# A change to a kernel

A Trainium2 kernel in raw Bass. Each change is traced through the code before it is run; then its result is given, and at the end why.

## The inputs

The reference program's inputs, by name, type and shape:

~~~text
x: float32 [4, 1024, 256]
ctx_1024: float32 [4, 77, 256]
fside_Bx16xSxS2_0: float32 [4, 16, 1024, 77]
L0_xattn_Wq: float32 [256, 256]
L0_xattn_bq: float32 [256]
L0_xattn_Wk: float32 [256, 256]
L0_xattn_bk: float32 [256]
L0_xattn_Wv: float32 [256, 256]
L0_xattn_bv: float32 [256]
L0_xattn_W1: float32 [256, 256]
L0_xattn_b1: float32 [256]
L0_xattn_W2: float32 [256, 256]
L0_xattn_b2: float32 [256]
L0_xattn_W3: float32 [256, 256]
L0_xattn_b3: float32 [256]
L0_xattn_gamma: float32 [1]
L1_xattn_wq: float32 [256, 1024]
L1_xattn_bq: float32 [1024]
L1_xattn_wk: float32 [256, 1024]
L1_xattn_bk: float32 [1024]
L1_xattn_wv: float32 [256, 1024]
L1_xattn_bv: float32 [1024]
L1_xattn_wo: float32 [1024, 256]
L1_xattn_bo: float32 [256]
L1_xattn_ln_g: float32 [256]
L1_xattn_ln_b: float32 [256]
~~~

## The kernel

This version passes the check below. Parts that the changes do not touch are left out, as marked.

~~~python
from contextlib import ExitStack
import concourse.bass as bass
from concourse import mybir
F32 = mybir.dt.float32
F32R = mybir.dt.float32r
ALU = mybir.AluOpType
ACT = mybir.ActivationFunctionType
AX = mybir.AxisListType
P = 128
NB, SEQ, D = 4, 1024, 256
KEYS, HEADS, DK = 77, 16, 64
DC = D // P
TILES = SEQ // P
GROUP = 4
GROUPS = TILES // GROUP
PAIRS = HEADS // 2
HK = HEADS * KEYS
HKP = -(-HK // P) * P
CH = HKP // P
PW = 2 * KEYS
AK = NB * KEYS
BANK = 512
# ... lines 23 to 26 left out
HALVES = [(0, HEADS // 2), (HEADS // 2, HEADS)]
SLOTS = 4
YSLOTS = 4
VSTRIDE = P + PW
VWIDTH = P + PAIRS * VSTRIDE
SCALE = DK ** -0.5
EPS = 1e-6
# ... lines 34 to 39 stand in the diff
R_BV0, R_B1, R_B2, R_B3, R_LNG, R_LNB = range(6)
def build(nc, x, xT, cT, fside, wq0, wk0T, wv0T, w1T, w2T, w3T, wqT, wk, wv, wo, cols, rows, bo, gamma, ident_in, out):
    x_v = x.rearrange("(b g i p) d -> p b g i d", b=NB, g=GROUPS, i=GROUP)
# ... lines 43 to 45 left out
    with ExitStack() as ctx:
        def sb(name, shape, dt=F32):
            return ctx.enter_context(nc.sbuf_tensor(name, shape, dt))
        def sem(name):
            return ctx.enter_context(nc.semaphore(name))
        wqT_sb = sb("wqT_sb", [P, PAIRS, D])
        wo_sb = sb("wo_sb", [P, PAIRS, D])
        kh_all = sb("kh_all", [P, PAIRS, AK])
        vh_all = sb("vh_all", [P, PAIRS, AK])
        bq_rep = sb("bq_rep", [P, PAIRS, P])
        m_all = sb("m_all", [P, DC, (NB - 1) * KEYS + P])
        rb0 = sb("rb0", [P, AK])
        vvs_hi = sb("vvs_hi", [P, NB * BANK], F32R)
        vvs_lo = sb("vvs_lo", [P, NB * BANK], F32R)
        ln_gb = sb("ln_gb", [P, 2, D])
        ident = sb("ident", [P, P])
        cols_sb = sb("cols_sb", [P, NCOLS])
        small = sb("small", [P, 8])
        bk8 = sb("bk8", [P, PAIRS])
        bo_sb = sb("bo_sb", [1, D])
        sel_h0 = sb("sel_h0", [1, P])
        blk_k = sb("blk_k", [P, PAIRS * PW])
# ... lines 68 to 73 left out
        fs = sb("fs", [P, SLOTS * HKP])
# ... lines 75 to 83 left out
        work = sb("work", [P, (YSLOTS + 4) * D])
# ... lines 85 to 92 left out
        rsum0 = sb("rsum0", [P, TILES])
        stats = sb("stats", [P, 6])
# ... lines 95 to 108 stand in the diff
        bias_rows = blk_k[:, 0:4 * D].rearrange("p (r d) -> p r d", r=4)
        bq0_rep = rb1[:, DC * AK:DC * AK + DC * P].rearrange("p (c n) -> p c n", c=DC)
        ps = [ctx.enter_context(nc.psum_tensor(f"bank{i}", [P, BANK], F32)) for i in range(8)]
# ... lines 112 to 126 stand in the diff
        scores_filled, pT_filled, out_filled = (sem(n) for n in ("scores_filled", "pT_filled", "out_filled"))
        blk_k_ready, g_hi_ready, exp0_done, aT_hi_ready = (sem(n) for n in ("blk_k_ready", "g_hi_ready", "exp0_done", "aT_hi_ready"))
        tanh_ready, x1T_hi_ready, vo_hi_ready, pT_hi_ready, exp_done = (sem(n) for n in ("tanh_ready", "x1T_hi_ready", "vo_hi_ready", "pT_hi_ready", "exp_done"))
        blk_v_ready, e_biased, negmax0_ready, rsum0_ready, g_lo_ready = (sem(n) for n in ("blk_v_ready", "e_biased", "negmax0_ready", "rsum0_ready", "g_lo_ready"))
        rb1_ready, aT_lo_ready, gated, x1T_lo_ready, vo_lo_ready = (sem(n) for n in ("rb1_ready", "aT_lo_ready", "gated", "x1T_lo_ready", "vo_lo_ready"))
        s_biased, negmax_ready, rsum_ready, pT_lo_ready = (sem(n) for n in ("s_biased", "negmax_ready", "rsum_ready", "pT_lo_ready"))
        y_summed, y_stats, y_meanvar, var_ready, y_normed = (sem(n) for n in ("y_summed", "y_stats", "y_meanvar", "var_ready", "y_normed"))
        attn_ready, x1_ready, f_biased, probs_ready = (sem(n) for n in ("attn_ready", "x1_ready", "f_biased", "probs_ready"))
        rstd_ready, y_scaled, y_final = (sem(n) for n in ("rstd_ready", "y_scaled", "y_final"))
# ... lines 136 to 146 stand in the diff
        block = ctx.enter_context(nc.Block())
        @block.sync
        def _(sp):
            def load_xT(b):
                sp.dma_start(xT_sb[:, :, :], xT_v[:, :, bass.ds(b * SEQ, SEQ)]).then_inc(xT_loaded, 16)
            def load_x(b, g):
                sp.dma_start(xrow[:, g * GROUP * D:(g + 1) * GROUP * D].rearrange("p (i d) -> p i d", i=GROUP),
                             x_v[:, bass.ds(b, 1), g, :, :].rearrange("p b i d -> p (b i) d")).then_inc(x_loaded[g], 16)
            def load_f(b, s):
                sp.dma_start(f_slot(s), f_v[:, bass.ds(b * TILES + s, 1), :].rearrange("p t n -> p (t n)")).then_inc(f_loaded[s % SLOTS], 16)
            def store(b, s):
                sp.wait_ge(y_final, b * TILES + s + 1)
                sp.dma_start(out_v[:, bass.ds(b * TILES + s, 1), :].rearrange("p t n -> p (t n)"),
                             y[:, s % YSLOTS, :]).then_inc(out_stored[s % YSLOTS], 16)
            def batch(b, first, last):
                if not first:
                    store(b - 1, 5)
# ... lines 164 to 170 stand in the diff
                        if s + 2 < TILES:
                            load_f(b, s + 2)
                        elif not last:
                            load_f(b + 1, s + 2 - TILES)
                    elif s + 2 < TILES:
# ... lines 176 to 181 stand in the diff
                    if s >= 3:
                        store(b, s - 3)
                    if s == 6 and not last:
# ... lines 185 to 206 stand in the diff
            batch(NB - 1, False, True)
            for s in (5, 6, 7):
                store(NB - 1, s)
            for i in range(YSLOTS):
                sp.wait_ge(out_stored[i], 16 * NB * TILES // YSLOTS)
        @block.tensor
        def _(pe):
            mm = nc.tensor.matmul
            def three_pass(dst, a_hi, a_lo, b_hi, b_lo, start, stop):
                mm(dst, a_hi, b_hi, start=start, stop=False)
                mm(dst, a_hi, b_lo, start=False, stop=False)
# ... lines 218 to 236 stand in the diff
                        if what == "kT0":
                            ins = mm(dst[:, 0:AK], wk0_sb[:, c, n * P:(n + 1) * P], cT_sb[:, c, :], start=first, stop=last)
# ... lines 239 to 274 left out
            def rb_fill(b, k):
# ... lines 276 to 281 left out
            def attnT(b, g):
                pe.wait_ge(e_biased, b * GROUPS + g + 1)
                pe.wait_ge(attn_ready, b * GROUPS + g + 1)
                for i in range(GROUP):
                    ins = nc.tensor.transpose(L0_BANK[g][:, i * P:(i + 1) * P], attn[:, (g * GROUP + i) * P:(g * GROUP + i + 1) * P], ident[:, :])
                ins.then_inc(attnT_filled, 1)
            def l0_out(b, i):
# ... lines 289 to 297 left out
                three_pass(GATE_BANK[i % NG][:, :], aT_hi[:, i, :], aT_lo[:, i, :], vvs_hi[:, v], vvs_lo[:, v], True, True).then_inc(l0_filled, 1)
            def x1T(b, i, prev):
                pe.wait_ge(x1_ready, b * TILES + i + 1)
                if i >= NX:
# ... lines 302 to 308 stand in the diff
                for c in range(DC):
                    ins = nc.tensor.transpose(X1T_BANK[i % NX][:, c * P:(c + 1) * P], xrow[:, i * D + c * P:i * D + (c + 1) * P], ident[:, :])
                ins.then_inc(x1T_filled, 1)
            def vo_fill(b, n, prev):
# ... lines 313 to 316 left out
                elif n == 1:
                    pe.wait_ge(x1T_lo_ready, (b + 1) * TILES)
# ... lines 319 to 330 left out
            def scores(b, s, k, first_tile_of_batch):
                if k == 0:
                    pe.wait_ge(x1T_lo_ready, b * TILES + s + 1)
# ... lines 334 to 340 stand in the diff
                    pe.wait_ge(s_biased, 3 * (b * TILES + s) - 2 + k)
                a, e = SCORE_COLS[k]
# ... lines 343 to 361 left out
            def pv(b, s, k):
                pe.wait_ge(pT_lo_ready, 3 * (b * TILES + s) + k + 1)
                if k == 0 and s == 0:
                    pe.wait_ge(x1T_lo_ready, (b + 1) * TILES)
# ... lines 366 to 372 left out
            def head(b, prev, cur):
# ... lines 374 to 376 left out
                    energy(b, 1, prev)
                if prev:
# ... lines 379 to 385 stand in the diff
                    pT(b - 1, 6, 2)
                if cur:
                    for n in range(3, 6):
                        g_fill(b, n, prev)
                if prev:
# ... lines 391 to 413 stand in the diff
                            x1T(b, i - X1T_LAG, prev)
            def batch(b, prev):
                head(b, prev, True)
                for s in range(TILES):
# ... lines 418 to 423 stand in the diff
                    pT(b, s - 2, 0)
                    scores(b, s, 0, False)
# ... lines 426 to 428 left out
                    pv(b, s - 2, 0)
                    scores(b, s, 2, False)
# ... lines 431 to 440 stand in the diff
            with pe.Fori(1, NB) as b:
                batch(b, True)
            head(NB, True, False)
# ... lines 444 to 468 stand in the diff
                    act.wait_ge(su_filled, i + 1)
                    if what == "kT0":
                        ins = nc.scalar.activation(kT0[:, n, :], src, ACT.Identity, bias=cols_sb[:, C_BK0 + n:C_BK0 + n + 1])
                    elif what == "kh":
                        if n == 0:
                            act.wait_ge(wsum_ready, 1)
                        ins = nc.scalar.activation(kh_all[:, n, :], src, ACT.Identity, bias=bk8[:, n:n + 1], scale=SCALE)
# ... lines 476 to 487 stand in the diff
                act.wait_ge(g_filled, b * 6 + n + 1)
                copy(g_hi[:, c, a:e], S_BANK[k][:, 0:e - a]).then_inc(g_hi_ready, 1)
            def vo_split(b, n):
                act.wait_ge(vo_filled, b * VO_FILLS + n + 1)
                copy(vo_hi[:, 2 * n:2 * n + 2, :].rearrange("p c n -> p (c n)"), T_BANK[n % 2][:, :]).then_inc(vo_hi_ready, 1)
            def exp0(b, g):
                act.wait_ge(negmax0_ready, b * GROUPS + g + 1)
                for i in range(g * GROUP, (g + 1) * GROUP):
                    e = attn[:, i * P:i * P + KEYS]
                    ins = nc.scalar.activation(e, e, ACT.Exp, bias=negmax0[:, i:i + 1], accum_out=sums0[:, i:i + 1])
                ins.then_inc(exp0_done, 1)
            def aT_split(b, g):
                act.wait_ge(attnT_filled, b * GROUPS + g + 1)
                copy(aT_hi[:, g * GROUP:(g + 1) * GROUP, :].rearrange("p i n -> p (i n)"), L0_BANK[g][:, :]).then_inc(aT_hi_ready, 1)
# ... lines 502 to 506 left out
            def x1T_split(b, i):
                act.wait_ge(x1T_filled, b * TILES + i + 1)
                copy(x1T_hi[:, i, :], X1T_BANK[i % NX][:, 0:D]).then_inc(x1T_hi_ready, 1)
            def pT_split(b, s, k):
                c0, c1 = PT_FILLS[k]
                act.wait_ge(pT_filled, 3 * (b * TILES + s) + k + 1)
                copy(pt_hi[:, c0:c1, :].rearrange("p c n -> p (c n)"), T_BANK[PT_BANK[k]][:, 0:(c1 - c0) * P]).then_inc(pT_hi_ready, 1)
            def exp(b, s, h0, h1):
                if h0 == 0:
                    act.wait_ge(negmax_ready, b * TILES + s + 1)
                for h in range(h0, h1):
                    e = f_slot(s, h * KEYS, (h + 1) * KEYS)
                    ins = nc.scalar.activation(e, e, ACT.Exp, bias=negmax[:, s % 2, h:h + 1], accum_out=sums[:, s % 2, h:h + 1])
# ... lines 520 to 529 stand in the diff
                    for n in range(3):
# ... lines 531 to 551 stand in the diff
                        if i >= X1T_LAG:
                            x1T_split(b, i - X1T_LAG)
# ... lines 554 to 568 stand in the diff
                    pT_split(b, s - 2, 1)
                    exp(b, s - 1, 2, 5)
# ... lines 571 to 577 stand in the diff
                batch(b, True)
            head(NB, True, False)
        @block.vector
# ... lines 581 to 601 stand in the diff
                        ins = v.tensor_scalar(vT0[:, n, :], src, cols_sb[:, C_BV0 + n:C_BV0 + n + 1], None, ALU.add)
                    elif what == "vh":
                        ins = v.tensor_scalar(vh_all[:, n, :], src, cols_sb[:, C_BV1 + n:C_BV1 + n + 1], None, ALU.add)
# ... lines 605 to 621 stand in the diff
                view = blk_v[:, P:].rearrange("p (r n) -> p r n", r=PAIRS)
                v.tensor_copy(view[0:DK, :, 0:KEYS], vh_all[0:DK, :, bass.ds(b * KEYS, KEYS)])
                v.tensor_copy(view[DK:P, :, KEYS:PW], vh_all[DK:P, :, bass.ds(b * KEYS, KEYS)]).then_inc(blk_v_ready, 1)
            def energy(b, g):
                e = attn[:, g * GROUP * P:(g + 1) * GROUP * P].rearrange("p (i n) -> p i n", i=GROUP)[:, :, 0:KEYS]
                dve.wait_ge(energy_filled, b * GROUPS + g + 1)
                v.tensor_tensor(e, L0_BANK[g][:, :].rearrange("p (i n) -> p i n", i=GROUP)[:, :, 0:KEYS],
                                rb0[:, bass.ds(b * KEYS, KEYS)].unsqueeze(1).broadcast_to([P, GROUP, KEYS]), ALU.add).then_inc(e_biased, 1)
                dve.wait_ge(e_biased, b * GROUPS + g + 1)
                v.tensor_reduce(negmax0[:, g * GROUP:(g + 1) * GROUP], e, AX.X, ALU.max, negate=True).then_inc(negmax0_ready, 1)
            def rsum0_of(b, g):
                dve.wait_ge(exp0_done, b * GROUPS + g + 1)
                v.reciprocal(rsum0[:, g * GROUP:(g + 1) * GROUP], sums0[:, g * GROUP:(g + 1) * GROUP]).then_inc(rsum0_ready, 1)
# ... lines 635 to 639 left out
            def rb_copy(b, k, prev):
                a, e = SCORE_COLS[k]
                if k == 0 and prev:
                    dve.wait_ge(f_biased, b * TILES)
                dve.wait_ge(rb_filled, 3 * b + k + 1)
                v.tensor_scalar(rb1[:, a:e], S_BANK[k][:, 0:e - a], 0.5, None, ALU.mult).then_inc(rb1_ready, 1)
            def aT_split(b, g):
                dve.wait_ge(aT_hi_ready, b * GROUPS + g + 1)
                sl = slice(g * GROUP, (g + 1) * GROUP)
                v.tensor_tensor(aT_lo[:, sl, :].rearrange("p i n -> p (i n)"), L0_BANK[g][:, :],
                                aT_hi[:, sl, :].rearrange("p i n -> p (i n)"), ALU.subtract).then_inc(aT_lo_ready, 1)
            def gate(b, i, prev):
                dve.wait_ge(tanh_ready, b * TILES + i + 1)
                if i >= 2 or prev:
                    dve.wait_ge(x1_ready, b * TILES + i - 1)
                v.scalar_tensor_tensor(out=o_sb[:, i % 2, :], in0=th[:, i % 2, :], scalar=1.0, in1=GATE_BANK[i % NG][:, 0:D],
                                       op0=ALU.add, op1=ALU.mult).then_inc(gated, 1)
# ... lines 657 to 659 left out
            def vo_split(b, n):
                dve.wait_ge(vo_hi_ready, b * VO_FILLS + n + 1)
                v.tensor_tensor(vo_lo[:, 2 * n:2 * n + 2, :].rearrange("p c n -> p (c n)"), T_BANK[n % 2][:, :],
                                vo_hi[:, 2 * n:2 * n + 2, :].rearrange("p c n -> p (c n)"), ALU.subtract).then_inc(vo_lo_ready, 1)
# ... lines 664 to 670 left out
            def s_max(b, s):
                dve.wait_ge(s_biased, 3 * (b * TILES + s + 1))
                v.tensor_reduce(negmax[:, s % 2, :], f_slot(s).rearrange("p (h n) -> p h n", h=HEADS), AX.X, ALU.max,
                                negate=True).then_inc(negmax_ready, 1)
            def recip(b, s, half):
                h0, h1 = HALVES[half]
                dve.wait_ge(exp_done, 2 * (b * TILES + s) + half + 1)
                v.reciprocal(rsum[:, s % 2, h0:h1], sums[:, s % 2, h0:h1]).then_inc(rsum_ready, 1)
            def pT_split(b, s, k):
                c0, c1 = PT_FILLS[k]
                dve.wait_ge(pT_hi_ready, 3 * (b * TILES + s) + k + 1)
                v.tensor_tensor(pt_lo[:, c0:c1, :].rearrange("p c n -> p (c n)"), T_BANK[PT_BANK[k]][:, 0:(c1 - c0) * P],
                                pt_hi[:, c0:c1, :].rearrange("p c n -> p (c n)"), ALU.subtract).then_inc(pT_lo_ready, 1)
            def ln_stats(b, s, may_be_first):
# ... lines 685 to 688 left out
                yt = y[:, s % YSLOTS, :]
# ... lines 690 to 696 stand in the diff
                v.tensor_scalar(var_eps[:, s % YSLOTS:s % YSLOTS + 1], meanvar[:, s % YSLOTS, 1:2], EPS, None, ALU.add).then_inc(var_ready, 1)
            def ln_norm(b, s):
                yt = y[:, s % YSLOTS, :]
                dve.wait_ge(rstd_ready, b * TILES + s + 1)
                v.tensor_scalar(yt, yt, meanvar[:, s % YSLOTS, 0:1], rstd[:, s % YSLOTS:s % YSLOTS + 1],
# ... lines 702 to 712 stand in the diff
                    for n in range(3):
# ... lines 714 to 751 stand in the diff
            def batch(b, prev):
                head(b, prev, True)
                for s in range(TILES):
# ... lines 755 to 766 stand in the diff
                    s_bias(b, s, 0)
                    pT_split(b, s - 2, 1)
# ... lines 769 to 774 left out
                    s_max(b, s)
                    recip(b, s - 1, 1)
# ... lines 777 to 783 stand in the diff
                batch(b, True)
            head(NB, True, False)
        @block.gpsimd
        def _(pool):
            g_ = nc.gpsimd
            def f_bias(b, s):
                pool.wait_ge(f_loaded[s % SLOTS], 16 * ((TILES // SLOTS) * b + s // SLOTS + 1))
                if s == 0:
                    pool.wait_ge(rb1_ready, 3 * (b + 1))
                g_.tensor_tensor(f_slot(s), f_slot(s), rb1[:, :], ALU.add).then_inc(f_biased, 1)
            def normalise(b, s, half):
                h0, h1 = HALVES[half]
                pool.wait_ge(rsum_ready, 2 * (b * TILES + s) + half + 1)
                p = f_slot(s, h0 * KEYS, h1 * KEYS).rearrange("p (h n) -> p h n", n=KEYS)
                g_.tensor_tensor(p, p, rsum[:, s % 2, h0:h1].unsqueeze(2).broadcast_to([P, h1 - h0, KEYS]), ALU.mult).then_inc(probs_ready, 1)
            def normalise0(b, g):
                pool.wait_ge(rsum0_ready, b * GROUPS + g + 1)
                e = attn[:, g * GROUP * P:(g + 1) * GROUP * P].rearrange("p (i n) -> p i n", i=GROUP)[:, :, 0:KEYS]
                g_.tensor_tensor(e, e, rsum0[:, g * GROUP:(g + 1) * GROUP].unsqueeze(2).broadcast_to([P, GROUP, KEYS]),
                                 ALU.mult).then_inc(attn_ready, 1)
            def x1(b, i):
# ... lines 805 to 808 left out
                g_.tensor_tensor(xt, xt, o_sb[:, i % 2, :], ALU.add).then_inc(x1_ready, 1)
            def rstd_of(b, s):
                pool.wait_ge(var_ready, b * TILES + s + 1)
                j = s % YSLOTS
                g_.tensor_tensor(rstd[:, j:j + 1], var_eps[:, j:j + 1], small[:, 1:2], ALU.pow).then_inc(rstd_ready, 1)
            def ln_affine(b, s):
                yt = y[:, s % YSLOTS, :]
                pool.wait_ge(y_normed, b * TILES + s + 1)
# ... lines 817 to 845 stand in the diff
                for s in range(TILES):
                    if s > 2:
# ... lines 848 to 856 stand in the diff
            g_.memset(sel_h0[:, :], 0.0).then_inc(pool_chain, 1)
            pool.wait_ge(pool_chain, 1)
            g_.memset(sel_h0[:, 0:KEYS], 1.0).then_inc(pads_set, 1)
# ... lines 860 to 871 stand in the diff
                batch(b, True)
            head(NB, True, False)
# ... lines 874 to 900 left out
~~~

## The check

Each version is built for the chip and then run in the instruction-level simulator with its race detector on. The run must end, and the outputs must be finite and agree with the reference within bounds. A version can fail by a data race, a semaphore race, a deadlock, NaN or inf, wrong values, a read of memory that it has not written, or a refusal by the build. The simulator fills memory that was never written with NaN and refuses most reads of bytes that still belong to an earlier tile.

## Change 1, to the kernel above

~~~diff
--- before.py
+++ after.py
@@ -34,6 +34,7 @@
 VO_FILLS = CH // 2
 X1T_LAG = 2
 VO_IN_STEP = [range(0, 3), range(3, VO_FILLS)]
+VO_EXP = [0, 4, 8, 12, 14, 16]
 assert SCALE == 0.125 and CH == PT_FILLS[-1][1]
 C_BK0, C_BV0, C_BQ0, C_BQ1, C_BK1, C_BV1 = 0, 2, 4, 6, 14, 22
 NCOLS = 30
@@ -95,14 +96,15 @@
         meanvar = sb("meanvar", [P, YSLOTS, 2])
         var_eps = sb("var_eps", [P, YSLOTS])
         rstd = sb("rstd", [P, YSLOTS])
-        wk_sb = fs[:, 0:DC * HEADS * DK].rearrange("p (c n) -> p c n", c=DC)
-        wv_sb = fs[:, DC * HEADS * DK:2 * DC * HEADS * DK].rearrange("p (c n) -> p c n", c=DC)
+        fs_slots = fs[:, :].rearrange("p (s n) -> p s n", s=SLOTS)
+        wk_sb = fs_slots[:, 0:DC, 0:HEADS * DK]
+        wv_sb = fs_slots[:, DC:2 * DC, 0:HEADS * DK]
         w123 = xrow[:, 0:3 * DC * D].rearrange("p (w n) -> p w n", w=3)
         wsum = attn[:, 0:DC * D]
         wk0_sb = work[:, 0:DC * D].rearrange("p (c n) -> p c n", c=DC)
         wv0_sb = work[:, DC * D:2 * DC * D].rearrange("p (c n) -> p c n", c=DC)
         wq0_sb = work[:, 2 * DC * D:3 * DC * D].rearrange("p (c n) -> p c n", c=DC)
-        vvs_raw = work[:, 3 * DC * D:3 * DC * D + BANK]
+        vvs_raw = [work[0:KEYS, 3 * DC * D:3 * DC * D + BANK], work[0:KEYS, 0:BANK]]
         kT0 = blk_v[:, 0:DC * AK].rearrange("p (c n) -> p c n", c=DC)
         vT0 = blk_v[:, DC * AK:2 * DC * AK].rearrange("p (c n) -> p c n", c=DC)
         cT_sb = rb1[:, 0:DC * AK].rearrange("p (c n) -> p c n", c=DC)
@@ -112,15 +114,17 @@
         S_BANK, T_BANK, O_BANK, E_BANK, X_BANK = ps[0:3], ps[3:5], ps[5], ps[6], ps[7]
         L0_BANK = [E_BANK, X_BANK]
         GATE_BANK = [E_BANK, X_BANK, S_BANK[1], S_BANK[2]]
-        X1T_BANK = [O_BANK, T_BANK[1], S_BANK[0]]
+        X1T_BANK = [T_BANK[1], O_BANK, S_BANK[0]]
         NG, NX = len(GATE_BANK), len(X1T_BANK)
-        ld_ctx, ld_w0, ld_wkv, ld_w123, ld_vec, ld_w1 = (sem(f"ld_{n}") for n in ("ctx", "w0", "wkv", "w123", "vec", "w1"))
+        X1T_IN_S0 = max(i for i in range(TILES) if i % NX == 2)
+        ld_ctx, ld_wk0, ld_wv0, ld_wq0, ld_wk, ld_wv = (sem(f"ld_{n}") for n in ("ctx", "wk0", "wv0", "wq0", "wk", "wv"))
+        ld_w123, ld_cols, ld_vec, ld_w1 = (sem(f"ld_{n}") for n in ("w123", "cols", "vec", "w1"))
         f_loaded = [sem(f"f_loaded{i}") for i in range(SLOTS)]
         xT_loaded = sem("xT_loaded")
         x_loaded = [sem(f"x_loaded{g}") for g in range(GROUPS)]
         out_stored = [sem(f"out_stored{i}") for i in range(YSLOTS)]
         consts_set, wsum_ready, su_filled, su_act, su_dve = (sem(n) for n in ("consts_set", "wsum_ready", "su_filled", "su_act", "su_dve"))
-        vvs_step, pads_set = sem("vvs_step"), sem("pads_set")
+        vvs_hi_ready, vvs_lo_ready, pads_set = sem("vvs_hi_ready"), sem("vvs_lo_ready"), sem("pads_set")
         vvs_chain, pool_chain = sem("vvs_chain"), sem("pool_chain")
         energy_filled, g_filled, rb_filled, attnT_filled = (sem(n) for n in ("energy_filled", "g_filled", "rb_filled", "attnT_filled"))
         l0_filled, x1T_filled, vo_filled = (sem(n) for n in ("l0_filled", "x1T_filled", "vo_filled"))
@@ -136,11 +140,12 @@
         def f_slot(s, a=0, b=HK):
             return fs[:, (s % SLOTS) * HKP + a:(s % SLOTS) * HKP + b]
         SETUP = ([("kT0", i, "act") for i in range(DC)] + [("vT0", i, "dve") for i in range(DC)]
-                 + [kv for j in range(PAIRS) for kv in (("kh", j, "act"), ("vh", j, "dve"))]
-                 + [("m", i, "act") for i in range(DC)] + [("rb0", 0, "dve")] + [("vvs", b, "dve") for b in range(NB)])
+                 + [("m", i, "act") for i in range(DC)] + [("rb0", 0, "dve")] + [("vvs", b, "dve") for b in range(NB)]
+                 + [("kh", j, "act") for j in range(PAIRS)] + [("vh", j, "dve") for j in range(PAIRS)])
         N_SETUP = len(SETUP)
-        N_PADS_EARLY, N_PADS = 5, 9
-        HEAD_WEIGHTS_USED = 2 * DC + 2 * PAIRS
+        FILL_OF = {(what, n): i for i, (what, n, _) in enumerate(SETUP)}
+        VVS_DONE, KH_DONE = FILL_OF["vvs", NB - 1] + 1, FILL_OF["kh", PAIRS - 1] + 1
+        N_PADS_EARLY, N_PADS = 6, 9
         def evacuated(i):
             who = SETUP[i][2]
             return (su_act if who == "act" else su_dve), sum(w == who for _, _, w in SETUP[:i + 1])
@@ -164,7 +169,6 @@
                     store(b - 1, 6)
                     sp.wait_ge(y_summed, b * TILES)
                     load_x(b, 1)
-                    store(b - 1, 7)
                 for s in range(TILES):
                     if s >= 2:
                         sp.wait_ge(pT_filled, 3 * (b * TILES + s - 1))
@@ -176,6 +180,8 @@
                         if not first:
                             sp.wait_ge(pT_filled, 3 * (b * TILES + s - 1))
                         load_f(b, s + 2)
+                    if s == 1 and not first:
+                        store(b - 1, 7)
                     if s == 0 and not last:
                         sp.wait_ge(energy_filled, GROUPS * (b + 1))
                         load_xT(b + 1)
@@ -185,22 +191,23 @@
                         sp.wait_ge(y_summed, b * TILES + 4)
                         load_x(b + 1, 0)
             sp.dma_start(cT_sb, cT.rearrange("(c p) n -> p c n", p=P)).then_inc(ld_ctx, 16)
-            sp.dma_start(wk0_sb, wk0T.rearrange("(c p) n -> p c n", p=P)).then_inc(ld_w0, 16)
-            sp.dma_start(wv0_sb, wv0T.rearrange("(c p) n -> p c n", p=P)).then_inc(ld_w0, 16)
-            sp.dma_start(wk_sb, wk.rearrange("(c p) n -> p c n", p=P)).then_inc(ld_wkv, 16)
-            sp.dma_start(wv_sb, wv.rearrange("(c p) n -> p c n", p=P)).then_inc(ld_wkv, 16)
-            sp.dma_start(wq0_sb, wq0.rearrange("(c p) n -> p c n", p=P)).then_inc(ld_w0, 16)
+            sp.dma_start(wk0_sb, wk0T.rearrange("(c p) n -> p c n", p=P)).then_inc(ld_wk0, 16)
+            sp.dma_start(wv0_sb, wv0T.rearrange("(c p) n -> p c n", p=P)).then_inc(ld_wv0, 16)
+            sp.dma_start(wq0_sb, wq0.rearrange("(c p) n -> p c n", p=P)).then_inc(ld_wq0, 16)
             for i, w in enumerate((w1T, w2T, w3T)):
                 sp.dma_start(w123[:, i, :].rearrange("p (c n) -> p c n", c=DC), w.rearrange("(c p) n -> p c n", p=P)).then_inc(ld_w123, 16)
+            sp.dma_start(wk_sb, wk.rearrange("(c p) n -> p c n", p=P)).then_inc(ld_wk, 16)
+            sp.dma_start(wv_sb, wv.rearrange("(c p) n -> p c n", p=P)).then_inc(ld_wv, 16)
             load_xT(0)
             sp.dma_start(wqT_sb[:, :, :], wqT.rearrange("(c p) n -> p c n", p=P)).then_inc(ld_w1, 16)
             sp.dma_start(wo_sb[:, :, :], wo.rearrange("(c p) n -> p c n", p=P)).then_inc(ld_w1, 16)
             sp.wait_ge(wsum_ready, 2)
             load_x(0, 0)
             load_x(0, 1)
-            sp.wait_ge(su_filled, HEAD_WEIGHTS_USED)
+            sp.wait_ge(su_filled, KH_DONE)
             load_f(0, 0)
             load_f(0, 1)
+            sp.wait_ge(su_filled, N_SETUP)
             batch(0, True, False)
             with sp.Fori(1, NB - 1) as b:
                 batch(b, False, False)
@@ -218,19 +225,19 @@
                 return mm(dst, a_lo, b_hi, start=False, stop=stop)
             def setup():
                 pe.wait_ge(ld_ctx, 16)
-                pe.wait_ge(ld_w0, 48)
+                loads = {"kT0": ld_wk0, "vT0": ld_wv0, "m": ld_wq0, "kh": ld_wk, "vh": ld_wv}
                 for i, (what, n, _) in enumerate(SETUP):
                     if i >= 8:
                         pe.wait_ge(*evacuated(i - 8))
                     dst = ps[i % 8]
-                    if what == "kh" and n == 0:
-                        pe.wait_ge(ld_wkv, 32)
+                    if n == 0 and what in loads:
+                        pe.wait_ge(loads[what], 16)
                     if what == "m" and n == 0:
-                        pe.wait_ge(*evacuated(DC - 1))
+                        pe.wait_ge(*evacuated(FILL_OF["kT0", DC - 1]))
                     if what == "rb0":
                         pe.wait_ge(consts_set, 1)
                     if what == "vvs" and n == 0:
-                        pe.wait_ge(*evacuated(2 * DC - 1))
+                        pe.wait_ge(*evacuated(FILL_OF["vT0", DC - 1]))
                         pe.wait_ge(wsum_ready, 2)
                     for c in range(DC):
                         first, last = c == 0, c == DC - 1
@@ -302,7 +309,7 @@
                     pe.wait_ge(x1T_lo_ready, b * TILES + i - NX + 1)
                 elif i == 2:
                     pe.wait_ge(rb1_ready, 3 * b + 1)
-                elif prev and i == 0:
+                elif prev and i == 1:
                     pe.wait_ge(y_summed, b * TILES)
                 elif prev:
                     pe.wait_ge(pT_lo_ready, 3 * b * TILES - 1)
@@ -334,7 +341,7 @@
                 if first_tile_of_batch:
                     if k == 0:
                         pe.wait_ge(g_lo_ready, (b + 1) * 6)
-                        pe.wait_ge(x1T_lo_ready, (b + 1) * TILES)
+                        pe.wait_ge(x1T_lo_ready, b * TILES + X1T_IN_S0 + 1)
                     else:
                         pe.wait_ge(gated, (b + 1) * TILES)
                 else:
@@ -379,7 +386,7 @@
                     pT(b - 1, 6, 0)
                     pT(b - 1, 6, 1)
                 if cur:
-                    pe.wait_ge(blk_k_ready, b + 1)
+                    pe.wait_ge(blk_k_ready, 2 * (b + 1))
                     for n in range(3):
                         g_fill(b, n, prev)
                 if prev:
@@ -391,23 +398,27 @@
                     for k in range(3):
                         pv(b - 1, 6, k)
                 if cur:
+                    for k in range(3):
+                        rb_fill(b, k)
                     attnT(b, 0)
                 if prev:
                     pT(b - 1, 7, 0)
                     pT(b - 1, 7, 1)
                 if cur:
-                    rb_fill(b, 0)
-                    rb_fill(b, 1)
+                    attnT(b, 1)
                 if prev:
                     pT(b - 1, 7, 2)
                 if cur:
-                    rb_fill(b, 2)
-                    attnT(b, 1)
-                if prev:
-                    for k in range(3):
-                        pv(b - 1, 7, k)
-                if cur:
-                    for i in range(TILES + X1T_LAG):
+                    l0_out(b, 0)
+                if prev:
+                    pv(b - 1, 7, 0)
+                    pv(b - 1, 7, 1)
+                if cur:
+                    l0_out(b, 1)
+                if prev:
+                    pv(b - 1, 7, 2)
+                if cur:
+                    for i in range(2, TILES + X1T_LAG - 1):
                         if i < TILES:
                             l0_out(b, i)
                         if i >= X1T_LAG:
@@ -418,6 +429,8 @@
                     if s < 2:
                         for k in range(3):
                             scores(b, s, k, s == 0)
+                            if s == 0 and k == 0:
+                                x1T(b, TILES - 1, prev)
                         for n in VO_IN_STEP[s]:
                             vo_fill(b, n, prev)
                         continue
@@ -431,10 +444,9 @@
                     pv(b, s - 2, 1)
                     pv(b, s - 2, 2)
             setup()
-            for who, i in (("act", 0), ("dve", 0)):
-                last = max(n for n in range(N_SETUP) if SETUP[n][2] == who)
-                pe.wait_ge(*evacuated(last))
-            pe.wait_ge(vvs_step, 3 * NB)
+            for what in ("kh", "vh"):
+                pe.wait_ge(*evacuated(FILL_OF[what, PAIRS - 1]))
+            pe.wait_ge(vvs_lo_ready, NB)
             pe.wait_ge(pads_set, N_PADS)
             pe.wait_ge(ld_w1, 32)
             batch(0, False)
@@ -444,25 +456,23 @@
         @block.scalar
         def _(act):
             copy = nc.scalar.copy
-            act.dma_start(ident[:, :], ident_in).then_inc(ld_vec, 16)
-            act.dma_start(cols_sb[:, :], cols).then_inc(ld_vec, 16)
+            act.dma_start(cols_sb[:, :], cols).then_inc(ld_cols, 16)
             act.dma_start(small[:, 0:1], gamma.partition_broadcast(P)).then_inc(ld_vec, 16)
             act.dma_start(bias_rows, rows[R_BV0:R_B3 + 1, :].partition_broadcast(P)).then_inc(ld_vec, 16)
+            act.dma_start(ident[:, :], ident_in).then_inc(ld_vec, 16)
+            act.dma_start(bo_sb[:, :], bo).then_inc(ld_vec, 16)
             act.dma_start(ln_gb[:, :, :], rows[R_LNG:R_LNB + 1, :].partition_broadcast(P)).then_inc(ld_vec, 16)
-            act.dma_start(bo_sb[:, :], bo).then_inc(ld_vec, 16)
             def setup():
-                act.wait_ge(ld_vec, 96)
+                act.wait_ge(ld_cols, 16)
                 for c in range(DC):
                     ins = copy(bq0_rep[:, c, :], cols_sb[:, C_BQ0 + c:C_BQ0 + c + 1].broadcast_to([P, P]))
                 ins.then_inc(consts_set, 1)
-                for pr in range(PAIRS):
-                    copy(bq_rep[:, pr, :], cols_sb[:, C_BQ1 + pr:C_BQ1 + pr + 1].broadcast_to([P, P]))
                 act.wait_ge(pads_set, N_PADS_EARLY)
                 for i, (what, n, who) in enumerate(SETUP):
                     src = ps[i % 8][:, 0:AK]
                     if what == "vvs":
-                        act.wait_ge(vvs_step, 3 * n + 1)
-                        copy(vvs_hi[0:KEYS, n * BANK:(n + 1) * BANK], vvs_raw[0:KEYS, :]).then_inc(vvs_step, 1)
+                        act.wait_ge(*evacuated(i))
+                        copy(vvs_hi[0:KEYS, n * BANK:(n + 1) * BANK], vvs_raw[n % 2]).then_inc(vvs_hi_ready, 1)
                         continue
                     if who != "act":
                         continue
@@ -476,12 +486,9 @@
                     else:
                         ins = copy(m_all[:, n, 0:AK], src)
                     ins.then_inc(su_act, 1)
-            def blk_k_copy(b, prev):
-                if prev:
-                    act.wait_ge(rb_filled, 3 * b)
-                view = blk_k[:, :].rearrange("p (r n) -> p r n", r=PAIRS)
-                copy(view[0:DK, :, 0:KEYS], kh_all[0:DK, :, bass.ds(b * KEYS, KEYS)])
-                copy(view[DK:P, :, KEYS:PW], kh_all[DK:P, :, bass.ds(b * KEYS, KEYS)]).then_inc(blk_k_ready, 1)
+                for pr in range(PAIRS):
+                    ins = copy(bq_rep[:, pr, :], cols_sb[:, C_BQ1 + pr:C_BQ1 + pr + 1].broadcast_to([P, P]))
+                ins.then_inc(consts_set, 1)
             def g_split(b, n):
                 c, k = n // 3, n % 3
                 a, e = SCORE_COLS[k]
@@ -520,10 +527,8 @@
                     if h + 1 in (HALVES[0][1], HALVES[1][1]):
                         ins.then_inc(exp_done, 1)
             def head(b, prev, cur):
-                if cur:
-                    blk_k_copy(b, prev)
-                if prev:
-                    exp(b - 1, 7, 0, 7)
+                if prev:
+                    exp(b - 1, 7, 0, 8)
                     pT_split(b - 1, 6, 0)
                     pT_split(b - 1, 6, 1)
                 if cur:
@@ -531,21 +536,24 @@
                         g_split(b, n)
                 if prev:
                     pT_split(b - 1, 6, 2)
-                    exp(b - 1, 7, 7, 10)
+                    exp(b - 1, 7, 8, 11)
                 if cur:
                     for n in range(3, 6):
                         g_split(b, n)
+                if prev:
+                    exp(b - 1, 7, 11, 16)
+                if cur:
                     exp0(b, 0)
-                if prev:
-                    exp(b - 1, 7, 10, 16)
-                if cur:
+                    exp0(b, 1)
                     aT_split(b, 0)
-                    exp0(b, 1)
-                if prev:
-                    for k in range(3):
-                        pT_split(b - 1, 7, k)
+                if prev:
+                    pT_split(b - 1, 7, 0)
+                    pT_split(b - 1, 7, 1)
                 if cur:
                     aT_split(b, 1)
+                if prev:
+                    pT_split(b - 1, 7, 2)
+                if cur:
                     for i in range(TILES + X1T_LAG):
                         if i < TILES:
                             tanh(b, i)
@@ -554,15 +562,10 @@
             def batch(b, prev):
                 head(b, prev, True)
                 for s in range(TILES):
-                    if s == 0:
-                        for n in VO_IN_STEP[0]:
+                    if s < 2:
+                        for n in VO_IN_STEP[s]:
                             vo_split(b, n)
-                        continue
-                    if s == 1:
-                        exp(b, 0, 0, HALVES[0][1])
-                        for n in VO_IN_STEP[1]:
-                            vo_split(b, n)
-                        exp(b, 0, HALVES[1][0], HEADS)
+                            exp(b, 0, VO_EXP[n], VO_EXP[n + 1])
                         continue
                     pT_split(b, s - 2, 0)
                     exp(b, s - 1, 0, 2)
@@ -571,7 +574,7 @@
                     pT_split(b, s - 2, 2)
                     exp(b, s - 1, 5, HEADS)
             setup()
-            act.wait_ge(su_dve, 2 * DC // 2 + PAIRS)
+            act.wait_ge(vvs_lo_ready, NB)
             act.wait_ge(pads_set, N_PADS)
             batch(0, False)
             with act.Fori(1, NB) as b:
@@ -581,21 +584,13 @@
         def _(dve):
             v = nc.vector
             def setup():
-                dve.wait_ge(ld_vec, 96)
+                dve.wait_ge(ld_cols, 16)
                 v.tensor_scalar(bk8[:, :], cols_sb[:, C_BK1:C_BK1 + PAIRS], SCALE, None, ALU.mult).then_inc(wsum_ready, 1)
-                v.tensor_scalar(small[:, 0:1], small[:, 0:1], 0.5, None, ALU.mult).then_inc(vvs_chain, 1)
-                v.tensor_tensor(bias_rows[:, 1, :], bias_rows[:, 1, :], bias_rows[:, 2, :], ALU.add).then_inc(vvs_chain, 1)
-                dve.wait_ge(vvs_chain, 2)
-                v.tensor_tensor(bias_rows[:, 1, :], bias_rows[:, 1, :], bias_rows[:, 3, :], ALU.add).then_inc(vvs_chain, 1)
-                v.tensor_scalar(bias_rows[:, 0, :], bias_rows[:, 0, :], small[:, 0:1], None, ALU.mult).then_inc(vvs_chain, 1)
-                dve.wait_ge(ld_w123, 48)
-                v.tensor_tensor(wsum, w123[:, 0, :], w123[:, 1, :], ALU.add).then_inc(vvs_chain, 1)
-                dve.wait_ge(vvs_chain, 5)
-                dve.wait_ge(pads_set, N_PADS_EARLY)
-                v.tensor_tensor(wsum, wsum, w123[:, 2, :], ALU.add).then_inc(wsum_ready, 1)
                 for i, (what, n, who) in enumerate(SETUP):
                     if who != "dve":
                         continue
+                    if what == "rb0":
+                        sums_of_weights()
                     src = ps[i % 8][:, 0:AK]
                     dve.wait_ge(su_filled, i + 1)
                     if what == "vT0":
@@ -605,17 +600,35 @@
                     elif what == "rb0":
                         ins = v.tensor_copy(rb0[:, :], src)
                     else:
+                        if n >= 2:
+                            dve.wait_ge(vvs_lo_ready, n - 1)
+                        v.scalar_tensor_tensor(out=vvs_raw[n % 2][:, 0:D], in0=ps[i % 8][0:KEYS, 0:D], scalar=small[0:KEYS, 0:1],
+                                               in1=bias_rows[0:KEYS, 0, :], op0=ALU.mult, op1=ALU.add).then_inc(vvs_chain, 1)
+                        v.tensor_tensor(vvs_raw[n % 2][:, D:2 * D], ps[i % 8][0:KEYS, D:2 * D], bias_rows[0:KEYS, 1, :],
+                                        ALU.add).then_inc(su_dve, 1)
                         if n:
-                            dve.wait_ge(vvs_step, 3 * n)
-                        v.scalar_tensor_tensor(out=vvs_raw[0:KEYS, 0:D], in0=ps[i % 8][0:KEYS, 0:D], scalar=small[0:KEYS, 0:1],
-                                               in1=bias_rows[0:KEYS, 0, :], op0=ALU.mult, op1=ALU.add).then_inc(su_dve, 1)
-                        v.tensor_tensor(vvs_raw[0:KEYS, D:2 * D], ps[i % 8][0:KEYS, D:2 * D], bias_rows[0:KEYS, 1, :],
-                                        ALU.add).then_inc(vvs_step, 1)
-                        dve.wait_ge(vvs_step, 3 * n + 2)
-                        v.tensor_tensor(vvs_lo[0:KEYS, n * BANK:(n + 1) * BANK], vvs_raw[0:KEYS, :],
-                                        vvs_hi[0:KEYS, n * BANK:(n + 1) * BANK], ALU.subtract).then_inc(vvs_step, 1)
+                            vvs_split(n - 1)
+                        if n == NB - 1:
+                            vvs_split(n)
                         continue
                     ins.then_inc(su_dve, 1)
+            def sums_of_weights():
+                dve.wait_ge(ld_w123, 48)
+                v.tensor_tensor(wsum, w123[:, 0, :], w123[:, 1, :], ALU.add).then_inc(vvs_chain, 1)
+                dve.wait_ge(vvs_chain, 1)
+                v.tensor_tensor(wsum, wsum, w123[:, 2, :], ALU.add).then_inc(wsum_ready, 1)
+                dve.wait_ge(ld_vec, 80)
+                v.tensor_scalar(small[:, 0:1], small[:, 0:1], 0.5, None, ALU.mult).then_inc(vvs_chain, 1)
+                v.tensor_tensor(bias_rows[:, 1, :], bias_rows[:, 1, :], bias_rows[:, 2, :], ALU.add).then_inc(vvs_chain, 1)
+                dve.wait_ge(vvs_chain, 3)
+                v.tensor_tensor(bias_rows[:, 1, :], bias_rows[:, 1, :], bias_rows[:, 3, :], ALU.add).then_inc(vvs_chain, 1)
+                v.tensor_scalar(bias_rows[:, 0, :], bias_rows[:, 0, :], small[:, 0:1], None, ALU.mult).then_inc(vvs_chain, 1)
+                dve.wait_ge(vvs_chain, 5)
+                dve.wait_ge(pads_set, N_PADS_EARLY)
+            def vvs_split(n):
+                dve.wait_ge(vvs_hi_ready, n + 1)
+                v.tensor_tensor(vvs_lo[0:KEYS, n * BANK:(n + 1) * BANK], vvs_raw[n % 2],
+                                vvs_hi[0:KEYS, n * BANK:(n + 1) * BANK], ALU.subtract).then_inc(vvs_lo_ready, 1)
             def blk_v_copy(b, prev):
                 if prev:
                     dve.wait_ge(vo_filled, b * VO_FILLS)
@@ -690,7 +703,7 @@
                 v.tensor_tensor(yt, O_BANK[:, 0:D], xrow[:, s * D:(s + 1) * D], ALU.add).then_inc(y_summed, 1)
                 dve.wait_ge(y_summed, t + 1)
                 v.bn_stats(stats[:, :], yt).then_inc(y_stats, 1)
-                dve.wait_ge(ld_vec, 96)
+                dve.wait_ge(ld_vec, 80)
                 dve.wait_ge(y_stats, t + 1)
                 v.bn_aggr(meanvar[:, s % YSLOTS, :], stats[:, :]).then_inc(y_meanvar, 1)
                 dve.wait_ge(y_meanvar, t + 1)
@@ -702,11 +715,11 @@
                                 ALU.subtract, ALU.mult).then_inc(y_normed, 1)
             def head(b, prev, cur):
                 if cur:
-                    blk_v_copy(b, prev)
                     energy(b, 0)
                     energy(b, 1)
                 if prev:
                     pT_split(b - 1, 6, 0)
+                    recip(b - 1, 7, 0)
                     pT_split(b - 1, 6, 1)
                     ln_norm(b - 1, 5)
                 if cur:
@@ -714,38 +727,44 @@
                         g_split(b, n)
                 if prev:
                     pT_split(b - 1, 6, 2)
-                    recip(b - 1, 7, 0)
                 if cur:
                     for n in range(3, 6):
                         g_split(b, n)
+                if prev:
+                    recip(b - 1, 7, 1)
+                if cur:
                     rsum0_of(b, 0)
                 if prev:
                     ln_stats(b - 1, 6, False)
-                    recip(b - 1, 7, 1)
+                if cur:
+                    rb_copy(b, 0, prev)
+                    rsum0_of(b, 1)
+                    rb_copy(b, 1, prev)
+                    rb_copy(b, 2, prev)
+                if prev:
+                    ln_norm(b - 1, 6)
                 if cur:
                     aT_split(b, 0)
-                    rsum0_of(b, 1)
-                if prev:
-                    ln_norm(b - 1, 6)
+                if prev:
                     pT_split(b - 1, 7, 0)
                     pT_split(b - 1, 7, 1)
                 if cur:
-                    rb_copy(b, 0, prev)
-                    rb_copy(b, 1, prev)
+                    aT_split(b, 1)
                 if prev:
                     pT_split(b - 1, 7, 2)
                 if cur:
-                    rb_copy(b, 2, prev)
-                    aT_split(b, 1)
+                    blk_v_copy(b, prev)
+                    gate(b, 0, prev)
+                    gate(b, 1, prev)
                 if prev:
                     ln_stats(b - 1, 7, False)
                 if cur:
-                    for i in range(TILES + X1T_LAG):
+                    for i in range(2, TILES + X1T_LAG):
                         if i < TILES:
                             gate(b, i, prev)
                         if i >= X1T_LAG:
                             x1T_split(b, i - X1T_LAG)
-                        if i == 1 and prev:
+                        if i == TILES - 1 and prev:
                             ln_norm(b - 1, 7)
                 elif prev:
                     ln_norm(b - 1, 7)
@@ -755,12 +774,16 @@
                     if s < 2:
                         for k in range(3):
                             s_bias(b, s, k)
-                        s_max(b, s)
-                        if s:
+                        if s == 0:
+                            s_max(b, 0)
+                            vo_split(b, 0)
+                            vo_split(b, 1)
                             recip(b, 0, 0)
-                        for n in VO_IN_STEP[s]:
-                            vo_split(b, n)
-                        if s:
+                            vo_split(b, 2)
+                        else:
+                            for n in VO_IN_STEP[1]:
+                                vo_split(b, n)
+                            s_max(b, 1)
                             recip(b, 0, 1)
                         continue
                     pT_split(b, s - 2, 0)
@@ -777,7 +800,6 @@
                     ln_stats(b, s - 2, not prev)
             setup()
             dve.wait_ge(su_filled, N_SETUP)
-            dve.wait_ge(su_act, evacuated(HEAD_WEIGHTS_USED + DC - 1)[1])
             dve.wait_ge(pads_set, N_PADS)
             batch(0, False)
             with dve.Fori(1, NB) as b:
@@ -817,29 +839,41 @@
                 g_.tensor_tensor(yt, yt, ln_gb[:, 0, :], ALU.mult).then_inc(y_scaled, 1)
                 pool.wait_ge(y_scaled, b * TILES + s + 1)
                 g_.tensor_tensor(yt, yt, ln_gb[:, 1, :], ALU.add).then_inc(y_final, 1)
+            def blk_k_copy(b, prev):
+                if prev:
+                    pool.wait_ge(rb_filled, 3 * b)
+                    pool.wait_ge(y_final, b * TILES - 3)
+                else:
+                    pool.wait_ge(*evacuated(FILL_OF["kh", PAIRS - 1]))
+                    pool.wait_ge(pads_set, N_PADS)
+                view = blk_k[:, :].rearrange("p (r n) -> p r n", r=PAIRS)
+                g_.tensor_copy(view[DK:P, :, KEYS:PW], kh_all[DK:P, :, bass.ds(b * KEYS, KEYS)]).then_inc(blk_k_ready, 1)
+                g_.tensor_copy(view[0:DK, :, 0:KEYS], kh_all[0:DK, :, bass.ds(b * KEYS, KEYS)]).then_inc(blk_k_ready, 1)
+                pool.wait_ge(blk_k_ready, 2 * (b + 1))
             def head(b, prev, cur):
-                if prev:
+                if cur:
+                    blk_k_copy(b, prev)
+                if prev:
+                    normalise(b - 1, 6, 0)
+                    normalise(b - 1, 6, 1)
                     rstd_of(b - 1, 5)
+                    normalise(b - 1, 7, 0)
                     ln_affine(b - 1, 5)
-                    normalise(b - 1, 7, 0)
+                    normalise(b - 1, 7, 1)
                 if cur:
                     normalise0(b, 0)
+                    normalise0(b, 1)
                 if prev:
                     rstd_of(b - 1, 6)
-                    normalise(b - 1, 7, 1)
-                if cur:
-                    normalise0(b, 1)
-                if prev:
                     ln_affine(b - 1, 6)
-                    rstd_of(b - 1, 7)
-                if cur:
+                if cur:
+                    f_bias(b, 0)
                     for i in range(TILES):
                         x1(b, i)
-                        if i == 1 and prev:
-                            ln_affine(b - 1, 7)
-                        if i == 3:
-                            f_bias(b, 0)
+                        if i == 3 and prev:
+                            rstd_of(b - 1, 7)
                 else:
+                    rstd_of(b - 1, 7)
                     ln_affine(b - 1, 7)
             def batch(b, prev):
                 head(b, prev, True)
@@ -848,9 +882,11 @@
                         rstd_of(b, s - 3)
                     if s + 1 < TILES:
                         f_bias(b, s + 1)
+                    if s == 0 and prev:
+                        ln_affine(b - 1, 7)
                     if s > 2:
                         ln_affine(b, s - 3)
-                    if s:
+                    if 0 < s < TILES - 1:
                         normalise(b, s - 1, 0)
                         normalise(b, s - 1, 1)
             g_.memset(small[:, 1:2], -0.5).then_inc(pads_set, 1)
@@ -860,12 +896,11 @@
             g_.memset(vvs_hi[:, :].bitcast(F32), 0.0).then_inc(pads_set, 1)
             g_.memset(vvs_lo[:, :].bitcast(F32), 0.0).then_inc(pads_set, 1)
             g_.memset(m_all[:, :, AK:], 0.0).then_inc(pads_set, 1)
-            pool.wait_ge(su_filled, HEAD_WEIGHTS_USED)
-            g_.memset(fs[:, :].rearrange("p (s n) -> p s n", s=SLOTS)[:, :, HK:], 0.0).then_inc(pads_set, 1)
-            pool.wait_ge(su_filled, N_SETUP)
-            pool.wait_ge(vvs_step, 3 * NB)
+            g_.memset(fs_slots[:, :, HK:], 0.0).then_inc(pads_set, 1)
+            pool.wait_ge(su_filled, VVS_DONE)
+            pool.wait_ge(vvs_lo_ready, NB)
+            g_.memset(blk_k[:, :], 0.0).then_inc(pads_set, 1)
             g_.memset(attn[:, :].rearrange("p (i n) -> p i n", i=TILES)[:, :, KEYS:], 0.0).then_inc(pads_set, 1)
-            g_.memset(blk_k[:, :], 0.0).then_inc(pads_set, 1)
             g_.memset(blk_v[:, :], 0.0).then_inc(pads_set, 1)
             batch(0, False)
             with pool.Fori(1, NB) as b:
~~~

### Trace

1. The hunks in order.
- Names: `VO_EXP`; `wk_sb`/`wv_sb` move into `fs_slots[:, 0:2 / 2:4, 0:1024]`; `vvs_raw` becomes two buffers, the second on `work[0:77, 0:512]`.
- Banks: `X1T_BANK` swaps `O_BANK` and `T_BANK[1]`; `X1T_IN_S0` is new. Semaphores: loads split, `vvs_step` becomes `vvs_hi_ready`/`vvs_lo_ready`.
- `SETUP` puts kh/vh last; `N_PADS_EARLY` goes to 6.
- SP: store 7 moves to `s == 1`; loads are reordered; f loads wait on `KH_DONE`.
- PE: setup waits, x1T waits, head order, `x1T(b, 7)` inside the first scores.
- ACT: `bq_rep` after setup, blk_k copy gone, head reordered, `exp` interleaved with `vo_split`.
- DVE: `sums_of_weights`, `vvs_split`, head and step 0/1 order. Pool: `blk_k_copy`, normalise of tile 6 in the head, `ln_affine` 7 in step 0, memset order.

2. Shapes. HK = 1232, HKP = 1280, CH = 10, VO_FILLS = 5. The pad memset writes columns 1232..1279 of each slot; wk/wv use 0..1023 and f rows use 0..1231. It is disjoint from both, so running it early is safe. `VO_EXP` has 6 entries, and 0,4,8,12,14,16 hits head 8 and head 16, so `exp_done` still rises twice.

3. Setup indices: kT0 0-1, vT0 2-3, m 4-5, rb0 6, vvs 7-10, kh 11-18, vh 19-26. `VVS_DONE` = 11, `KH_DONE` = 19, `N_SETUP` = 27. Fill 7 needs no bank wait; fill 11 waits on `evacuated(3)`; fill 15 waits on vvs 0. Each weight waits on its own semaphore at n == 0. Could PE stall on `wsum_ready` 2 at fill 7? DVE runs `sums_of_weights` before its rb0 wait and after vT0, needing only DMAs, so it does not.

4. vvs buffers. `vvs_raw[1]` overlaps wk0; DVE writes it after `su_filled` ≥ 9, past all kT0 fills. For n = 2, `vvs_lo_ready` ≥ 1 is supplied by `vvs_split(0)`, issued in trip n = 1. That split waited on `vvs_hi_ready` ≥ 1, so the ACT read is over too. At n = 3, `vvs_split(2)` then `vvs_split(3)` gives 4 = NB. ACT's `evacuated(i)` is met by the second of two DVE writes; the Trainium skill's PSUM page calls the VectorE queue strict FIFO, and `su_dve` rises at the later one's completion. The low split then waits on ACT, so its own raw read is ordered as well.

5. Pads: small, sel_h0, vvs_hi, vvs_lo, m_all, fs = 6; blk_k, attn, blk_v = 9. blk_k holds `bias_rows`, last read before `vvs_split(3)`; Pool waits `vvs_lo_ready` NB. blk_v holds kT0/vT0 and attn holds wsum; `su_filled` ≥ 11 covers their PE readers. rb1 holds cT, now needed through vh, but `rb_copy` waits on `rb_filled`, after all setup fills on PE.

6. DMA targets. `load_f(0,0)`, `(0,1)` overwrite wk after `KH_DONE`; slots 2 and 3 overwrite wv after `N_SETUP`. `load_x` overwrites w123 after `wsum_ready` 2, incremented by the add that reads the third matrix. `ld_vec` has five DMAs: 80. PE gets ident through `vvs_lo_ready`, since DVE waited for 80 first.

7. `bq_rep` is written after the last `su_act`, and no printed wait asks for `consts_set` 2. Could `rb_fill` read it early? `g_split` follows it in ACT's FIFO, and DVE's `g_split` follows `g_hi_ready`. `rb_fill` overwrites `S_BANK`, whose g contents those splits evacuate, so an order on `g_lo_ready` would carry `bq_rep`. `rb_fill`'s own waits are in left-out lines. Formerly `attnT(b, 0)` stood before it and carried `g_split` through `rsum0_of`; whether it relied on that cannot be read. This stays a residual risk.

8. X1T banks. i = 0,3,6 use `T_BANK[1]`; i = 0 with prev waits `pT_lo_ready` 3·8b−1, which is fill k = 1 of tile 7. i = 1,4,7 use `O_BANK`; i = 1 waits `y_summed` 8b, the last pv evacuation. i = 2,5 use `S_BANK[0]`; the first score waits 8b+6, covering i = 5. i = 7 is issued after that score, waits on `x1T_lo_ready` 8b+5, and `pv(b,0,0)` waits for 8b+8. `vo_fill` n = 1 waits for 8b+8, above what `T_BANK[1]` needs. DVE has `x1T_split(7)` before `s_bias`, and `x1T(7)` needs only x1 7 and split 4, so there is no cycle.

9. Head at b = 1, as a deadlock hunt.
- Pool copies blk_k: `rb_filled` ≥ 3 holds, and `y_final` ≥ 5 is its own count after `ln_affine` 4. Then normalise 6 needs recip 6, from DVE step 7.
- PE `pT(6,0)` follows; ACT splits after `exp(7,0,8)`; DVE splits, then recip 7 half 0, which that exp met. Is the rsum slot 1 reader, normalise 5, done? Pool issued it before normalise 6, whose `probs_ready` led to that split, so its increments precede.
- `ln_norm` 5 needs `rstd` 5, which Pool does next. g fills, `exp(7,8,11)`, `exp(7,11,16)`, recip 7 half 1, normalise 7 and normalise0 follow in one direction.
- DVE: `ln_stats` 6 (pv 6 precedes rb_fill on PE), `rb_copy` 0, `rsum0` 1, `rb_copy` 1, 2, `ln_norm` 6 (rstd 6 after normalise0 1, whose rsum0 is earlier). Pool's `f_bias(b,0)` then has `rb1_ready` 3(b+1).

10. Second half. PE runs attnT0, pT 7 k0,k1, attnT1, pT 7 k2, l0 0, pv, pv, l0 1, pv; ACT and DVE take the same sequence. `gate(0)` and `gate(1)` need x1 counts 8b−1 and 8b, already reached. `ln_stats` 7 needs `pv(7,2)`, which follows `l0_out(1)`, and that needs `aT_split(1)`, earlier on DVE. `load_x(b,1)` needs `y_summed` 8b, then x1(4). `rstd` 7 comes after x1(3); DVE `ln_norm` 7 at i = 7 waits for it. That closes without a loop.

11. Step 0 and 1. ACT vo 0, exp 0-4, vo 1, exp 4-8, vo 2, exp 8-12; DVE s_max 0, vo 0, vo 1, recip, vo 2. Each wait is met by an earlier item. Pool `ln_affine` 7 follows `f_bias(b,1)`, and its `y_normed` came in the head. SP stores 7 at s = 1 after `load_f(b,3)`, so slot 3's load does not hang on it, and y slot 3 is next written at tile 3.

12. Last trip: `head(4, True, False)` runs normalise 6, 7, rstd and affine 5, 6, 7, each once; DVE ends with `ln_norm` 7. The removed DVE wait on `su_act` guarded m/kh evacuation, which PE's own waits and `su_filled` now order for banks. Pool's new copies are SBUF only and legal there, at partitions 64 and 0, and `blk_k_ready` 2(b+1) needs both.

13. Forecast: no fault follows from the printed lines. The riskiest new access is x1T 7 in `O_BANK` after the first score, closed by `pe.wait_ge(x1T_lo_ready, (b + 1) * TILES)` in pv. If it fails, the likeliest form is a race at `rb_fill`'s hidden waits. A pass is expected.

Verdict before the run: it passes the check (chance of passing: 82 in 100).

### Result

The version passed the check.

## Why change 1 passed

A near version failed with a data race:

~~~text
RaceCondition: Serialization hazard (Pool instruction with Q7 core 4 reading SBUF partitions 64-79 then Pool instruction with Q7 core 0 reading SBUF partitions 64-79): the earlier instruction is Pool instruction #62 and engine Pool is only synchronized with Pool instructions through #61 when the current instruction issues; two Q7 cores both reading, or both writing, the same 16 SBUF partitions at the same time can corrupt data and hang the Pool engine (seen on trn2 hardware). Make the Pool engine wait for the earlier instruction's completion before it issues the current one.
Earlier instruction:
[cut]
~~~

From that version to this one:

~~~diff
--- before.py
+++ after.py
@@ -387,5 +387,5 @@
                     pT(b - 1, 6, 1)
                 if cur:
-                    pe.wait_ge(blk_k_ready, b + 1)
+                    pe.wait_ge(blk_k_ready, 2 * (b + 1))
                     for n in range(3):
                         g_fill(b, n, prev)
@@ -843,10 +843,12 @@
                 if prev:
                     pool.wait_ge(rb_filled, 3 * b)
+                    pool.wait_ge(y_final, b * TILES - 3)
                 else:
                     pool.wait_ge(*evacuated(FILL_OF["kh", PAIRS - 1]))
                     pool.wait_ge(pads_set, N_PADS)
                 view = blk_k[:, :].rearrange("p (r n) -> p r n", r=PAIRS)
-                g_.tensor_copy(view[0:DK, :, 0:KEYS], kh_all[0:DK, :, bass.ds(b * KEYS, KEYS)])
                 g_.tensor_copy(view[DK:P, :, KEYS:PW], kh_all[DK:P, :, bass.ds(b * KEYS, KEYS)]).then_inc(blk_k_ready, 1)
+                g_.tensor_copy(view[0:DK, :, 0:KEYS], kh_all[0:DK, :, bass.ds(b * KEYS, KEYS)]).then_inc(blk_k_ready, 1)
+                pool.wait_ge(blk_k_ready, 2 * (b + 1))
             def head(b, prev, cur):
                 if cur:
~~~

The easiest place to break is Pool's `blk_k_copy`. The rule comes from the message: two Q7 cores must not both read, or both write, the same 16 partitions without a completion wait between the two Pool instructions. Cores count from the operand's start partition. A full-height instruction reads partitions 64-79 with core 4, while the copy into `view[DK:P, ...]`, whose source `kh_all[DK:P, ...]` also starts at partition 64, reads them with core 0.

In the near version, #62 is likely the last add of `ln_affine(b - 1, 4)`; the pair's listing is cut. That fits "only synchronized ... through #61": `pool.wait_ge(y_scaled, ...)` covers the multiply before the add, but Pool had no wait for the add itself before the copy. At b = 1 the new `pool.wait_ge(y_final, b * TILES - 3)` asks for 8 - 3 = 5. Tiles 0 to 4 give five increments, so it waits for exactly that add. In the first batch `pool.wait_ge(pads_set, N_PADS)` waits for all nine counted memsets.

The two half copies use cores 0-3 on disjoint partitions. The trailing `pool.wait_ge(blk_k_ready, 2 * (b + 1))` separates them from the next full-height instruction; the message shows only the leading side, so removing this wait alone is not run. Both copies now increment, so PE's doubled wait covers both.

On a chip. No chip run of this version is shown, and a pass in the simulator leaves that open.

The trace in hindsight. Steps 9 and 12 met the deciding lines but read `y_final` ≥ 5 only for deadlock ("its own count after `ln_affine` 4") and `blk_k_ready` only as "needs both". No step asked which Q7 core serves partition 64, so the pass was reached without closing the real risk, and step 13 called x1T 7 riskiest.

One clause of step 3 is false: `sums_of_weights`, "needing only DMAs", also waits for `vvs_chain` and for `pads_set` 6, Pool's memsets. The `wsum_ready` increment to 2 comes before the pads wait, so its conclusion stands.

Step 7 rested on the left-out waits of `rb_fill`; the run reported no race there.

To carry over. When work moves to Pool with operands starting at another partition than its neighbours' operands, count each instruction's Q7 cores from its own start, and look for a completion wait on both sides wherever different cores read, or write, the same 16 partitions.
